# A change to a kernel

A Trainium2 kernel in Tile for eight cores. Each change is traced through the code before it is run; then its result is given, and at the end why.

## The inputs

From the reference program:

~~~python
kernel_name = 'mk_seq_postln_d2_jaxref_r8_73c77d'
~~~

The reference program's inputs, by name, type and shape, before any split over the cores:

~~~text
L0_attn_x: bfloat16 [16, 256, 128]
L0_attn_w_qkv: bfloat16 [128, 384]
L0_attn_w_out: bfloat16 [128, 128]
L0_ffn_gate_w: bfloat16 [128, 8]
L0_ffn_gate_b: bfloat16 [8]
L0_ffn_w1: bfloat16 [8, 128, 256]
L0_ffn_b1: bfloat16 [8, 256]
L0_ffn_w2: bfloat16 [8, 256, 128]
L0_ffn_b2: bfloat16 [8, 128]
L1_attn_w_in: bfloat16 [384, 128]
L1_attn_b_in: bfloat16 [384]
L1_attn_w_out: bfloat16 [128, 128]
L1_attn_b_out: bfloat16 [128]
L1_ffn_gate_w: bfloat16 [15, 128]
L1_ffn_fc1_w: bfloat16 [15, 256, 128]
L1_ffn_fc1_b: bfloat16 [15, 256]
L1_ffn_geglu_mult: bfloat16 [15, 128]
L1_ffn_fc2_w: bfloat16 [15, 128, 128]
L1_ffn_fc2_b: bfloat16 [15, 128]
L1_ffn_s_fc1_w: bfloat16 [512, 128]
L1_ffn_s_fc1_b: bfloat16 [512]
L1_ffn_s_geglu_mult: bfloat16 [256]
L1_ffn_s_fc2_w: bfloat16 [128, 256]
L1_ffn_s_fc2_b: bfloat16 [128]
~~~

## The kernel

This version passes the check below. Lines that stand in the diff are not repeated here, as marked.

~~~python
import numpy as np
import ml_dtypes
from concourse import mybir
from concourse.libnrt import PhysicalAddress
from concourse.replica_groups import get_dma_mask_from_physical, logical_to_physical_core_id
AF = mybir.ActivationFunctionType
OP = mybir.AluOpType
AX = mybir.AxisListType
BF = mybir.dt.bfloat16
F32 = mybir.dt.float32
SH8 = ("core_a", "core_b", "hbm")
EPS = 1e-5
OFFSET_B = 8.0
NOSYNC = mybir.DependencyInfo(mybir.DependencyClass.NoSync, mybir.DependencyReason.DATA)
SCALE = 1.0 / np.sqrt(8.0)
def input_shard_spec():
    return {"L0_attn_x": (SH8, None, None)}
def _constants():
# ... lines 19 to 25 stand in the diff
    p = np.arange(128)
# ... lines 27 to 37 stand in the diff
        o += v.shape[1]
    arr = np.concatenate(list(parts.values()), 1).astype(ml_dtypes.bfloat16)
    return arr, off
def kernel(tc, ins, outs):
    nc = tc.nc
    with tc.sbuf_pool(name="wt", bufs=1) as wt, tc.sbuf_pool(name="act", bufs=1) as ab, \
            tc.sbuf_pool(name="work", bufs=3) as wk, tc.psum_pool(name="ps", bufs=1) as ps:
        _body(tc, nc, ins, outs, wt, ab, wk, ps)
def _body(tc, nc, ins, outs, wt, ab, wk, ps):
# ... lines 47 to 110 stand in the diff
        mean = wk.tile([128, 32], F32, name="mean", tag="mean")
        nc.vector.tensor_reduce(mean[0:rows, 0:groups], src, axis=AX.X, op=OP.add)
        nc.vector.tensor_scalar(mean[0:rows, 0:groups], mean[0:rows, 0:groups], 1.0 / 128, None, op0=OP.mult)
# ... lines 114 to 131 stand in the diff
        nc.gpsimd.memset(vz[s][:], 0.0)
    def layer_norm_t(acc, s, name, vtag):
        sq = wk.tile([128, 256], BF, name="sq", tag="sq")
        nc.scalar.activation(sq[:], acc, AF.Square)
        var = psm("var") if vtag is None else vtag
        mm(var[:, 256:512], lhsT=K("avg"), rhs=sq[:], start=True, stop=True, skip_group_check=True)
        yield 0.6
        rstd = wk.tile([128, 256], F32, name="rstd", tag="rstd")
# ... lines 140 to 155 stand in the diff
            nc.vector.tensor_copy(kt[:], qk[:, 256:512])
            nc.scalar.activation(qt[:], qk[:, 0:256], AF.Copy)
        else:
            nc.vector.tensor_scalar(kt[:], qk[:, 256:512], bk, None, op0=OP.add)
            nc.scalar.activation(qt[:], qk[:, 0:256], AF.Identity, bias=bq)
        yield 0.5
        kz = [ab.tile([128, 256], BF, name=f"kz{layer}{s}{j}") for j in range(4)]
        def mkkz(j):
            nc.vector.tensor_scalar(kz[j][:], kt[:], hmask[:, j:j + 1], None, op0=OP.mult)
        mkkz(0)
        yield 0.3
        vp = psm("vp")
        for kb in range(2):
            mm(vp[:, kb * 128:(kb + 1) * 128], lhsT=x[:, kb * 128:(kb + 1) * 128], rhs=wv, start=True, stop=True)
        vzt = vz[s]
        dst = vzt[:].rearrange("p k c -> p (k c)").rearrange("p (a b) -> p a b", b=128)
        def mkvz(j):
            nc.vector.tensor_copy(dst[:, :, 40 * j:40 * j + 8],
                                  vp[:, 0:256].rearrange("p (a j d) -> p a j d", j=4, d=8)[:, :, j, :])
        oz = ps.tile([128, 512], F32, name="oz", tag="oz", bufs=1)
        firsts = []
        def scores(j):
            pts = []
            for half in range(2):
                st = ps.tile([128, 2, 512], F32, name="st", tag="S", bufs=2)
# ... lines 181 to 191 stand in the diff
                       rhs=qt[32 * g:32 * g + 32, 256 - kbw[1]:256],
                       start=not causal, stop=True, tile_position=(32 * g, 0), skip_group_check=True)
                pt = wk.tile([128, 2, 512], BF, name="pt", tag=f"pt{s}", bufs=4)
                nc.scalar.activation(pt[:, :, 0:wid], st[:, :, 0:wid], AF.Exp, scale=SCALE)
                pts.append(pt)
                yield 0.7 if causal else 0.95
            return pts
        def pv(j, pts):
            for kb in ((0, 1) if j == 0 else (1, 0)):
                q0 = 256 - kbw[kb]
                c0 = 0 if kb == 0 else 256
                for o in (1, 0):
                    for g in range(4):
                        lhs = vzt[:, kb, g * 128 + 32 * j:g * 128 + 32 * j + 32] if o == 0 else K("onesz", 32 * j, 32 * j + 32)
                        m_ = mm(oz[32 * g:32 * g + 32, 256 * o + q0:256 * o + 256], lhsT=lhs,
                                rhs=pts[g // 2][:, g % 2, c0:c0 + kbw[kb]],
                                start=(j == 0 and kb == 0 and o == 1), stop=(j == 3 and kb == 0),
                                tile_position=(0, 32 * g), skip_group_check=True)
                        if j == 0 and kb == 0:
                            if o == 1:
                                firsts.append(m_)
                            else:
                                tc.add_manual_dep(m_.ins, firsts[g].ins.name, NOSYNC, reason="group start first")
        prev = None
        for j in range(4):
            pts = yield from scores(j)
            if j < 3:
                mkkz(j + 1)
            mkvz(j)
            if prev is not None:
                pv(j - 1, prev)
# ... lines 223 to 239 stand in the diff
    def route(layer, s, gw, gb, E, topk):
        x = xt[s]
        lp = psm("lp")
# ... lines 243 to 249 stand in the diff
        m8 = wk.tile([128, 2, 8], F32, name="m8", tag="m8")
        for k in range(2):
            nc.vector.max(m8[:, k, :], lg[:, k, :])
# ... lines 253 to 259 stand in the diff
        z = wk.tile([128, 2], F32, name="z", tag="z")
        nc.vector.tensor_reduce(z[:], ex[:], axis=AX.X, op=OP.add)
        nc.vector.tensor_tensor(ek[:], ek[:], ex[:], op=OP.mult)
        yield 0.5
        if layer == 1:
            s3 = wk.tile([128, 2], F32, name="s3", tag="s3")
            nc.vector.tensor_reduce(s3[:], ek[:], axis=AX.X, op=OP.add)
# ... lines 267 to 275 stand in the diff
        cp = psm("cp", BF)
        for k in range(2):
            nc.tensor.transpose(cp[0:R, k * 128:(k + 1) * 128], cb[:, k, 0:R], K("eye"))
        ct = ab.tile([16, 256], BF, name=f"ct{layer}{s}")
        nc.vector.tensor_copy(ct[0:R, :], cp[0:R, 0:256])
        yield 0.5
        return ct
    def bcast_comb(layer, s, ct, E):
        row = ab.tile([1, E, 256], BF, name=f"row{layer}{s}")
        nc.sync.dma_start(out=row[0:1, :, :], in_=ct[0:E, :])
        cbb = ab.tile([128, E, 256], BF, name=f"cbb{layer}{s}")
        nc.gpsimd.partition_broadcast(cbb[:].rearrange("p e t -> p (e t)"), row[0:1, :, :].rearrange("o e t -> o (e t)"))
        return cbb
    def ffn0(s):
# ... lines 290 to 453 stand in the diff
        cbb = bcast_comb(1, s, ct, 15)
        fin[s] = (ct, cbb, x)
    def stream(s):
        yield from attn0(s)
        yield from ffn0(s)
        yield from attn1(s)
        yield from route1(s)
        if s == 0:
            yield 4.0
            yield from values(s)
    def drive(gens):
        live = [[t, n, g] for n, (t, g) in enumerate(gens)]
        while live:
            live.sort(key=lambda v: (v[0], v[1]))
            try:
                live[0][0] += next(live[0][2])
# ... lines 470 to 480 stand in the diff
            rank = arm.logical % 8
            root = PhysicalAddress.from_phys(logical_to_physical_core_id(arm.logical - rank, arm.node_id_4), arm.pa.node_id)
            if rank:
                for s in range(2):
                    cc.remote_dma(every[s][:, rank - 1, :], mine[:, 2 * s:2 * s + 2, :].rearrange("p k d -> p (k d)"),
                                  remote_sem=cc.sems[s], pid=root.pnc, routing_id=root.rid,
                                  dma_engine_mask=get_dma_mask_from_physical(arm.pa.phys, root.phys))
            else:
                cc.wait_entry_barrier(synchronizes=[every[0][:], every[1][:]])
                total = 0
                for r in range(1, 8):
                    src = logical_to_physical_core_id(arm.logical + r, arm.node_id_4)
                    total += bin(get_dma_mask_from_physical(src, arm.pa.phys)).count("1")
                for s in range(2):
                    cc.wait_inc(cc.sems[s], total, acquire=[every[s][:]])
    nc.sync.dma_start(out=out_v[:, 0, :, :, :].rearrange("p b k d -> p (b k) d"), in_=mine[:])
    for s in range(2):
        for k in range(2):
            nc.sync.dma_start(out=out_v[:, 1:8, s, k, :], in_=every[s][:, :, k * 128:(k + 1) * 128])
~~~

## The check

Each version is built for the chip and then run in the instruction-level simulator with its race detector on. The run must end, and the outputs must be finite and agree with the reference within bounds. A version can fail by a data race, a semaphore race, a deadlock, NaN or inf, wrong values, a read of memory that it has not written, or a refusal by the build. The simulator fills memory that was never written with NaN and refuses most reads of bytes that still belong to an earlier tile. Tile gives a tile its slot at its first write; tiles of one tag take their slots in the order in which the code first writes them, while other ready work may be reordered; a deadlock over slots is found when the kernel is built.

## Change 1, to the kernel above

~~~diff
--- before.py
+++ after.py
@@ -19,7 +19,6 @@
     eye = np.eye(128)
     cen = eye - 1.0 / 128
     avg = np.full((128, 128), 1.0 / 128)
-    ones = np.ones((128, 256))
     onesz = np.zeros((128, 4, 32))
     for j in range(4):
         onesz[:, j, 8 * j:8 * j + 8] = 1.0
@@ -27,11 +26,7 @@
     hmask = np.stack([((p // 8) % 4 == j).astype(float) for j in range(4)], 1)
     hmask = np.concatenate([hmask, np.zeros((128, 28))], 1)
     mt = np.where(p[None, :] > p[:, None], -1e30, 0.0)
-    i0i = np.concatenate([eye, np.zeros((128, 128)), eye], 1)
-    sel = np.zeros((128, 8, 128))
-    for e in range(8):
-        sel[e, e, :] = 1.0
-    parts = dict(sel=sel.reshape(128, 1024), eye=eye, cen=cen, avg=avg, ones=ones, onesz=onesz.reshape(128, 128), hmask=hmask, mt=mt, i0i=i0i)
+    parts = dict(eye=eye, eye2=eye, cen=cen, avg=avg, onesz=onesz.reshape(128, 128), hmask=hmask, mt=mt)
     off, o = {}, 0
     for k, v in parts.items():
         off[k] = (o, o + v.shape[1])
@@ -47,64 +42,59 @@
     mm = nc.tensor.matmul
     arr, off = _constants()
     ctab = nc.inline_tensor(arr, name="ctab")
+    xtt = wt.tile([128, 512], BF, name="xtt")
+    nc.sync.dma_start_transpose(out=xtt[:], in_=ins["L0_attn_x"][:].rearrange("b t d -> (b t) d"))
+    const = wt.tile([128, arr.shape[1]], BF, name="const")
+    nc.scalar.dma_start(out=const[:], in_=ctab[:])
     nc.scalar.preload_act_table_set("natural_log_exp_and_others")
-    x_sb = wt.tile([128, 4, 128], BF, name="x_sb")
-    nc.sync.dma_start(out=x_sb[:], in_=ins["L0_attn_x"][:].rearrange("b (k p) d -> p (b k) d", p=128))
-    const = wt.tile([128, arr.shape[1]], BF, name="const")
-    nc.gpsimd.dma_start(out=const[:], in_=ctab[:])
     def K(name, a=None, b=None):
         o0, o1 = off[name]
         return const[:, o0 if a is None else o0 + a:o1 if b is None else o0 + b]
-    wqkv0 = wt.tile([128, 384], BF, name="wqkv0")
-    nc.sync.dma_start(out=wqkv0[:], in_=ins["L0_attn_w_qkv"][:])
-    wo0_raw = wt.tile([128, 128], BF, name="wo0_raw")
-    nc.sync.dma_start(out=wo0_raw[:], in_=ins["L0_attn_w_out"][:])
-    gw0 = wt.tile([128, 8], BF, name="gw0")
-    nc.sync.dma_start(out=gw0[:], in_=ins["L0_ffn_gate_w"][:])
-    gb0 = wt.tile([1, 8], BF, name="gb0")
-    nc.sync.dma_start(out=gb0[:], in_=ins["L0_ffn_gate_b"][:].rearrange("(o e) -> o e", o=1))
-    w1 = wt.tile([128, 8, 256], BF, name="w1")
-    nc.sync.dma_start(out=w1[:], in_=ins["L0_ffn_w1"][:].rearrange("e c h -> c e h"))
-    w2_raw = wt.tile([128, 8, 256], BF, name="w2_raw")
-    nc.sync.dma_start(out=w2_raw[:], in_=ins["L0_ffn_w2"][:].rearrange("e (p j) c -> p e (j c)", j=2))
-    b1 = wt.tile([128, 2048], BF, name="b1")
-    nc.gpsimd.memset(b1[:], 0.0)
-    nc.sync.dma_start(out=b1[0:1, :], in_=ins["L0_ffn_b1"][:].rearrange("(o e) h -> o (e h)", o=1))
-    b2_raw = wt.tile([8, 128], BF, name="b2_raw")
-    nc.sync.dma_start(out=b2_raw[:], in_=ins["L0_ffn_b2"][:])
-    win_raw = wt.tile([128, 3, 128], BF, name="win_raw")
-    nc.sync.dma_start(out=win_raw[:], in_=ins["L1_attn_w_in"][:].rearrange("(k p) c -> p k c", p=128))
-    bin_sb = wt.tile([128, 3], BF, name="bin_sb")
-    nc.sync.dma_start(out=bin_sb[:], in_=ins["L1_attn_b_in"][:].rearrange("(k p) -> p k", p=128))
-    wo1_raw = wt.tile([128, 128], BF, name="wo1_raw")
-    nc.sync.dma_start(out=wo1_raw[:], in_=ins["L1_attn_w_out"][:])
-    bo1_raw = wt.tile([1, 128], BF, name="bo1_raw")
-    nc.sync.dma_start(out=bo1_raw[:], in_=ins["L1_attn_b_out"][:].rearrange("(o c) -> o c", o=1))
-    gw1_raw = wt.tile([15, 128], BF, name="gw1_raw")
-    nc.sync.dma_start(out=gw1_raw[:], in_=ins["L1_ffn_gate_w"][:])
-    fc1_raw = wt.tile([128, 15, 2, 128], BF, name="fc1_raw")
-    nc.sync.dma_start(out=fc1_raw[:], in_=ins["L1_ffn_fc1_w"][:].rearrange("e (p j) d -> p e j d", j=2))
-    sfc1_raw = wt.tile([128, 4, 128], BF, name="sfc1_raw")
-    nc.sync.dma_start(out=sfc1_raw[:], in_=ins["L1_ffn_s_fc1_w"][:].rearrange("(k p) d -> p k d", p=128))
-    fc2_raw = wt.tile([128, 15, 128], BF, name="fc2_raw")
-    nc.sync.dma_start(out=fc2_raw[:], in_=ins["L1_ffn_fc2_w"][:].rearrange("e d f -> d e f"))
-    sfc2_raw = wt.tile([128, 256], BF, name="sfc2_raw")
-    nc.sync.dma_start(out=sfc2_raw[:], in_=ins["L1_ffn_s_fc2_w"][:])
-    fb = wt.tile([128, 4352], BF, name="fb")
+    def load(name, shape, src, eng=None):
+        t = wt.tile(shape, BF, name=name)
+        (eng or nc.sync).dma_start(out=t[:], in_=src)
+        return t
+    wqkv0 = load("wqkv0", [128, 384], ins["L0_attn_w_qkv"][:])
+    wo0_raw = load("wo0_raw", [128, 128], ins["L0_attn_w_out"][:])
+    w2_raw = load("w2_raw", [128, 8, 2, 128], ins["L0_ffn_w2"][:].rearrange("e (j p) c -> p e j c", j=2), nc.gpsimd)
+    rows = wt.tile([53, 128], BF, name="rows")
+    nc.sync.dma_start(out=rows[0:16, :], in_=ins["L0_ffn_b1"][:].rearrange("e (j p) -> (e j) p", j=2))
+    w1 = load("w1", [128, 8, 256], ins["L0_ffn_w1"][:].rearrange("e c h -> c e h"))
+    gw0 = load("gw0", [128, 8], ins["L0_ffn_gate_w"][:])
+    gb0 = load("gb0", [1, 8], ins["L0_ffn_gate_b"][:].rearrange("(o e) -> o e", o=1))
+    b2_raw = load("b2_raw", [8, 128], ins["L0_ffn_b2"][:])
+    nc.sync.dma_start(out=rows[16:31, :], in_=ins["L1_ffn_geglu_mult"][:])
+    nc.sync.dma_start(out=rows[31:33, :], in_=ins["L1_ffn_s_geglu_mult"][:].rearrange("(k f) -> k f", k=2))
+    nc.sync.dma_start(out=rows[33:48, :], in_=ins["L1_ffn_fc1_b"][:, 0:128])
+    nc.sync.dma_start(out=rows[48:50, :], in_=ins["L1_ffn_s_fc1_b"][0:256].rearrange("(k f) -> k f", k=2))
+    nc.sync.dma_start(out=rows[50:53, :], in_=ins["L1_attn_b_in"][:].rearrange("(k p) -> k p", k=3))
+    gw1_raw = load("gw1_raw", [15, 128], ins["L1_ffn_gate_w"][:])
+    wo1_raw = load("wo1_raw", [128, 128], ins["L1_attn_w_out"][:])
+    bo1_raw = load("bo1_raw", [1, 128], ins["L1_attn_b_out"][:].rearrange("(o c) -> o c", o=1))
+    win = wt.tile([128, 384], BF, name="win")
+    nc.sync.dma_start_transpose(out=win[:], in_=ins["L1_attn_w_in"][:])
+    f2_raw = wt.tile([128, 17, 128], BF, name="f2_raw")
+    nc.sync.dma_start_transpose(out=f2_raw[:, 0:15, :].rearrange("p e d -> p (e d)"), in_=ins["L1_ffn_fc2_w"][:].rearrange("e d f -> (e d) f"))
+    for k in range(2):
+        nc.sync.dma_start_transpose(out=f2_raw[:, 15 + k, :], in_=ins["L1_ffn_s_fc2_w"][:, k * 128:(k + 1) * 128])
+    fw = wt.tile([128, 34, 128], BF, name="fw")
+    nc.sync.dma_start_transpose(out=fw[:, 0:30, :].rearrange("p e f -> p (e f)"), in_=ins["L1_ffn_fc1_w"][:].rearrange("e f d -> (e f) d"))
+    nc.sync.dma_start_transpose(out=fw[:, 30:34, :].rearrange("p e f -> p (e f)"), in_=ins["L1_ffn_s_fc1_w"][:])
+    fb = wt.tile([128, 17, 128], BF, name="fb")
     nc.gpsimd.memset(fb[:], 0.0)
-    nc.sync.dma_start(out=fb[0:1, 0:3840], in_=ins["L1_ffn_fc1_b"][:].rearrange("(o e) h -> o (e h)", o=1))
-    nc.sync.dma_start(out=fb[0:1, 3840:4352], in_=ins["L1_ffn_s_fc1_b"][:].rearrange("(o h) -> o h", o=1))
-    gm_raw = wt.tile([17, 128], BF, name="gm_raw")
-    nc.sync.dma_start(out=gm_raw[0:15, :], in_=ins["L1_ffn_geglu_mult"][:])
-    nc.sync.dma_start(out=gm_raw[15:17, :], in_=ins["L1_ffn_s_geglu_mult"][:].rearrange("(k f) -> k f", k=2))
-    fb2_raw = wt.tile([16, 128], BF, name="fb2_raw")
-    nc.sync.dma_start(out=fb2_raw[0:15, :], in_=ins["L1_ffn_fc2_b"][:])
-    nc.sync.dma_start(out=fb2_raw[15:16, :], in_=ins["L1_ffn_s_fc2_b"][:].rearrange("(o c) -> o c", o=1))
-    every = [ab.tile([128, 7, 256], BF, name=f"every{s}") for s in range(2)]
-    for s in range(2):
-        nc.gpsimd.memset(every[s][:], 0.0)
+    nc.sync.dma_start(out=fb[0:1, 0:15, :], in_=ins["L1_ffn_fc1_b"][:, 128:256].rearrange("(o e) f -> o e f", o=1))
+    nc.sync.dma_start(out=fb[0:1, 15:17, :], in_=ins["L1_ffn_s_fc1_b"][256:512].rearrange("(o k f) -> o k f", o=1, k=2))
+    fb2 = wt.tile([16, 128], BF, name="fb2")
+    nc.sync.dma_start(out=fb2[0:15, :], in_=ins["L1_ffn_fc2_b"][:])
+    nc.sync.dma_start(out=fb2[15:16, :], in_=ins["L1_ffn_s_fc2_b"][:].rearrange("(o c) -> o c", o=1))
     eps_t = wt.tile([128, 1], F32, name="eps_t")
-    nc.gpsimd.memset(eps_t[:], EPS)
+    nc.vector.memset(eps_t[:], EPS)
+    ones = wt.tile([128, 256], BF, name="ones")
+    nc.vector.memset(ones[:], 1.0)
+    b1m = wt.tile([128, 128], BF, name="b1m")
+    nc.vector.memset(b1m[:], 0.0)
+    bo1 = wt.tile([128, 128], BF, name="bo1")
+    nc.vector.memset(bo1[:], 0.0)
     def psm(name, dt=F32, tag="m", bufs=2):
         return ps.tile([128, 512 if dt == F32 else 1024], dt, name=name, tag=tag, bufs=bufs)
     def center_rows(dst, src, rows, groups, eng):
@@ -114,18 +104,15 @@
         eng.tensor_tensor(dst, src, mean[0:rows, 0:groups].unsqueeze(2).broadcast_to([rows, groups, 128]), op=OP.subtract)
     hmask = wt.tile([128, 4], F32, name="hmask")
     nc.vector.tensor_copy(hmask[:], K("hmask", 0, 4))
-    zero_row = wt.tile([1, 128], BF, name="zero_row")
-    nc.gpsimd.memset(zero_row[:], 0.0)
-    warm = wt.tile([128, 128], BF, name="warm")
-    nc.gpsimd.partition_broadcast(warm[:], zero_row[:])
-    xt = {}
     mine = ab.tile([128, 4, 128], BF, name="mine")
-    def load_xt(s):
-        pt = psm("pt", BF)
-        for k in range(2):
-            nc.tensor.transpose(pt[:, k * 128:(k + 1) * 128], x_sb[:, 2 * s + k, :], K("eye"))
-        xt[s] = ab.tile([128, 256], BF, name=f"xt0_{s}")
-        nc.vector.tensor_copy(xt[s][:], pt[:, 0:256])
+    every = [ab.tile([128, 7, 256], BF, name=f"every{s}") for s in range(2)]
+    xt = {s: xtt[:, s * 256:(s + 1) * 256] for s in range(2)}
+    cbt = {}
+    for layer in range(2):
+        for s in range(2):
+            cbt[layer, s] = wt.tile([128, 2, 16], BF, name=f"cb{layer}{s}")
+            nc.vector.memset(cbt[layer, s][:], 1.0)
+    flags = wt.tile([128, 4], F32, name="flags")
     vz = {}
     for s in range(2):
         vz[s] = wt.tile([128, 2, 512], BF, name=f"vz{s}")
@@ -140,16 +127,17 @@
         nc.scalar.activation(rstd[:], var[:, 256:512], AF.Ln, bias=eps_t[:])
         nc.scalar.activation(rstd[:], rstd[:], AF.Exp, scale=-0.5)
         yield 0.8
-        xt[s] = ab.tile([128, 256], BF, name=name)
-        nc.vector.tensor_tensor(xt[s][:], acc, rstd[:], op=OP.mult)
+        xn = ab.tile([128, 256], BF, name=name)
+        nc.vector.tensor_tensor(xn[:], acc, rstd[:], op=OP.mult)
+        xt[s] = xn[:]
         yield 0.4
     def attention(layer, s, wq, wk_, wv, bq, bk, wout, bout):
         causal = layer == 0
         kbw = [256, 128] if causal else [256, 256]
         x = xt[s]
         qk = psm("qk")
-        mm(qk[:, 256:512], lhsT=wk_, rhs=x[:], start=True, stop=True)
-        mm(qk[:, 0:256], lhsT=wq, rhs=x[:], start=True, stop=True)
+        mm(qk[:, 256:512], lhsT=wk_, rhs=x, start=True, stop=True)
+        mm(qk[:, 0:256], lhsT=wq, rhs=x, start=True, stop=True)
         qt = ab.tile([128, 256], BF, name=f"qt{layer}{s}")
         kt = ab.tile([128, 256], BF, name=f"kt{layer}{s}")
         if bq is None:
@@ -181,11 +169,12 @@
                 wid = sum(kbw)
                 if causal:
                     for i in range(2):
-                        mm(st[:, i, 0:384], lhsT=K("mt"), rhs=K("i0i"), start=True, stop=False)
+                        mm(st[:, i, :].rearrange("p (a b) -> p a b", b=128)[:, 0:3:2, :], lhsT=K("mt"), rhs=const[:, 0:256],
+                           start=True, stop=False)
                 for i in range(2):
                     g = half * 2 + i
                     mm(st[:, i, 0:256], lhsT=kz[j][32 * g:32 * g + 32, 0:128], rhs=qt[32 * g:32 * g + 32, :],
-                       start=not causal, stop=True, tile_position=(32 * g, 0))
+                       start=not causal, stop=True, tile_position=(32 * g, 0), skip_group_check=True)
                 for i in range(2):
                     g = half * 2 + i
                     mm(st[:, i, 256:wid], lhsT=kz[j][32 * g:32 * g + 32, 128:256],
@@ -223,17 +212,18 @@
             prev = pts
         pv(3, prev)
         yield 0.3
+        lz = wk.tile([128, 256], F32, name="lz", tag="lz")
         rz = wk.tile([128, 256], F32, name="rz", tag="rz")
-        nc.scalar.activation(rz[:], oz[:, 256:512], AF.Ln, scale=2.0 ** -32)
-        nc.scalar.activation(rz[:], rz[:], AF.Exp, scale=-1.0)
+        nc.scalar.activation(lz[:], oz[:, 256:512], AF.Ln, scale=2.0 ** -32)
+        nc.scalar.activation(rz[:], lz[:], AF.Exp, scale=-1.0)
         yield 0.9
         ot = ab.tile([128, 256], BF, name=f"ot{layer}{s}")
         nc.vector.scalar_tensor_tensor(ot[:], oz[:, 0:256], 2.0 ** -32, rz[:], op0=OP.mult, op1=OP.mult)
         yield 0.5
         acc = ps.tile([128, 512], F32, name="acc2", tag="oz", bufs=1)
-        mm(acc[:, 0:256], lhsT=K("cen"), rhs=x[:], start=True, stop=False)
+        mm(acc[:, 0:256], lhsT=K("cen"), rhs=x, start=True, stop=False)
         if bout is not None:
-            mm(acc[:, 0:256], lhsT=bout, rhs=K("ones"), start=False, stop=False)
+            mm(acc[:, 0:256], lhsT=bout, rhs=ones[:], start=False, stop=False)
         mm(acc[:, 0:256], lhsT=wout, rhs=ot[:], start=False, stop=True)
         yield 0.2
         yield from layer_norm_t(acc[:, 0:256], s, f"xa{layer}{s}", acc)
@@ -243,7 +233,7 @@
         for k in range(2):
             mm(lp[:, k * E:(k + 1) * E], lhsT=x[:, k * 128:(k + 1) * 128], rhs=gw, start=True, stop=gb is None)
             if gb is not None:
-                mm(lp[:, k * E:(k + 1) * E], lhsT=K("ones", 0, 128)[0:1, :], rhs=gb, start=False, stop=True)
+                mm(lp[:, k * E:(k + 1) * E], lhsT=ones[0:1, 0:128], rhs=gb, start=False, stop=True)
         lg = wk.tile([128, 2, E], F32, name="lg", tag="lg")
         nc.vector.tensor_copy(lg[:], lp[:, 0:2 * E].rearrange("p (k e) -> p k e", k=2))
         yield 0.3
@@ -253,7 +243,7 @@
         yield 0.3
         ex = wk.tile([128, 2, E], F32, name="ex", tag="ex")
         nc.vector.tensor_tensor(ex[:], lg[:], m8[:, :, 0:1].broadcast_to([128, 2, E]), op=OP.subtract)
-        nc.scalar.activation(ex[:], ex[:], AF.Exp)
+        last_exp.append(nc.scalar.activation(ex[:], ex[:], AF.Exp))
         yield 0.4
         ek = wk.tile([128, 2, E], F32, name="ek", tag="ek")
         nc.vector.tensor_tensor(ek[:], lg[:], m8[:, :, topk - 1:topk].broadcast_to([128, 2, E]), op=OP.is_ge)
@@ -267,9 +257,7 @@
             nc.vector.scalar_tensor_tensor(z[:], z[:], 1e-20, s3[:], op0=OP.mult, op1=OP.add)
         rz = wk.tile([128, 2], F32, name="rzr", tag="rzr")
         nc.vector.reciprocal(rz[:], z[:])
-        cb = wk.tile([128, 2, 16], BF, name="cb", tag="cb")
-        if layer == 1:
-            nc.gpsimd.memset(cb[:, :, 15:16], 1.0)
+        cb = cbt[layer, s]
         nc.vector.tensor_tensor(cb[:, :, 0:E], ek[:], rz[:].unsqueeze(2).broadcast_to([128, 2, E]), op=OP.mult)
         yield 0.6
         R = E if layer == 0 else 16
@@ -290,164 +278,164 @@
         x = xt[s]
         ct = yield from route(0, s, gw0[:], gb0[:], 8, 2)
         acc = ps.tile([128, 512], F32, name="acc", tag="acc", bufs=1)
-        mm(acc[:, 0:256], lhsT=K("cen"), rhs=x[:], start=True, stop=False)
-        cbs = None
+        mm(acc[:, 0:256], lhsT=K("cen"), rhs=x, start=True, stop=False)
+        cbs = ab.tile([128, 8, 256], BF, name=f"cbs{s}")
+        for h in range(2):
+            cbp = ps.tile([128, 2, 512], F32, name="cbp", tag="S", bufs=2)
+            for i in range(4):
+                e = h * 4 + i
+                mm(cbp[:, i // 2, (i % 2) * 256:(i % 2 + 1) * 256], lhsT=K("eye", e, e + 1)[0:8, :].broadcast_to([8, 128]), rhs=ct[0:8, :],
+                   start=True, stop=True)
+            nc.scalar.activation(cbs[:, h * 4:h * 4 + 4, :].rearrange("p e t -> p (e t)"),
+                                 cbp[:].rearrange("p a b -> p (a b)"), AF.Copy)
+            yield 0.9
+        def down(e, h):
+            for j in range(2):
+                mm(acc[:, 0:256], lhsT=w2[:, e, j, :], rhs=h[:, j, :], start=False, stop=False)
+        prev = None
         for e in range(8):
-            if e % 2 == 0:
-                cbp = psm("cbp")
-                for i in range(2):
-                    mm(cbp[:, i * 256:(i + 1) * 256], lhsT=K("sel", (e + i) * 128, (e + i + 1) * 128)[0:8, :], rhs=ct[0:8, :],
-                       start=True, stop=True)
-                cbs = wk.tile([128, 2, 256], BF, name="cbs", tag="cbs")
-                nc.scalar.activation(cbs[:].rearrange("p e t -> p (e t)"), cbp[:], AF.Copy)
             zp = psm("zp")
             for j in range(2):
-                mm(zp[:, j * 256:(j + 1) * 256], lhsT=w1[:, e, j::2], rhs=x[:], start=True, stop=False)
-                mm(zp[:, j * 256:(j + 1) * 256], lhsT=b1[:, e * 256 + j:(e + 1) * 256:2], rhs=K("ones"), start=False, stop=True)
+                mm(zp[:, j * 256:(j + 1) * 256], lhsT=w1[:, e, j * 128:(j + 1) * 128], rhs=x, start=True, stop=True)
             h = wk.tile([128, 2, 256], BF, name="h", tag="h")
-            nc.vector.scalar_tensor_tensor(h[:], zp[:].rearrange("p (j t) -> p j t", j=2), 0.0,
-                                           cbs[:, e % 2:e % 2 + 1, :].broadcast_to([128, 2, 256]), op0=OP.max, op1=OP.mult)
             for j in range(2):
-                mm(acc[:, 0:256], lhsT=w2[:, e, j * 128:(j + 1) * 128], rhs=h[:, j, :], start=False, stop=False)
+                nc.vector.scalar_tensor_tensor(h[:, j, :], zp[:, j * 256:(j + 1) * 256], nb1[:, 2 * e + j:2 * e + j + 1],
+                                               cbs[:, e, :], op0=OP.max, op1=OP.mult)
+            if prev is not None:
+                down(e - 1, prev)
+            prev = h
             yield 0.75
+        down(7, prev)
         mm(acc[:, 0:256], lhsT=b2c[:], rhs=ct[0:8, :], start=False, stop=True)
         yield from layer_norm_t(acc[:, 0:256], s, f"xf0{s}", acc)
     UNITS = [(2 * u, 2 * u + 1) for u in range(8)] + [(16,)]
-    def lin(o, b, part, x):
-        mm(o, lhsT=fw[:, b, 1 - part, :], rhs=x[:], start=True, stop=False)
-        c0 = b * 256 + (1 - part) * 128 if b < 15 else 3840 + (1 - part) * 256 + (b - 15) * 128
-        mm(o, lhsT=fb[:, c0:c0 + 128], rhs=K("ones"), start=False, stop=True)
+    def fblk(b, gate):
+        return fw[:, 2 * b + gate, :] if b < 15 else fw[:, 30 + 2 * gate + b - 15, :]
     av = [ab.tile([128, 17, 256], BF, name=f"av{s}") for s in range(2)]
     fin = {}
+    def weigh(dst, src, b, s):
+        if b < 15:
+            nc.vector.scalar_tensor_tensor(dst, src, cols[:, 33 + b:34 + b], fin[s][1][:, b, :], op0=OP.add, op1=OP.mult)
+        else:
+            nc.vector.tensor_scalar(dst, src, cols[:, 33 + b:34 + b], None, op0=OP.add)
     def values(s):
-        ct, cbb, x = fin[s]
+        x = fin[s][2]
         for un in UNITS:
-            n = len(un) * 256
             xp = psm("xp")
             for i, b in enumerate(un):
-                lin(xp[:, i * 256:(i + 1) * 256], b, 1, x)
-            tv = av[s][:, un[0]:un[0] + len(un), :].rearrange("p b t -> p (b t)")
-            nw = sum(1 for b in un if b < 15) * 256
-            if nw:
-                nc.vector.tensor_tensor(tv[:, 0:nw], xp[:, 0:nw],
-                                        cbb[:, un[0]:un[0] + nw // 256, :].rearrange("p b t -> p (b t)"), op=OP.mult)
-            if nw < n:
-                nc.vector.tensor_copy(tv[:, nw:n], xp[:, nw:n])
+                mm(xp[:, i * 256:(i + 1) * 256], lhsT=fblk(b, 0), rhs=x, start=True, stop=True)
+            for i, b in enumerate(un):
+                weigh(av[s][:, b, :], xp[:, i * 256:(i + 1) * 256], b, s)
             yield 0.75
+    last_exp = []
     def gelus(s, early):
         ct, cbb, x = fin[s]
-        for un in UNITS:
+        y = ps.tile([128, 512], F32, name="y", tag="acc" if s == 0 else "oz", bufs=1)
+        def fc2(un):
+            for b in un:
+                for k in range(2):
+                    ts = slice(k * 128, (k + 1) * 128)
+                    mm(y[:, ts], lhsT=av[s][:, b, ts], rhs=f2[:, b, :], start=False, stop=b == 16, skip_group_check=True)
+        for k in range(2):
+            ts = slice(k * 128, (k + 1) * 128)
+            mm(y[:, ts], lhsT=x[:, ts], rhs=K("eye"), start=k == 0, stop=False, skip_group_check=True)
+            mm(y[:, ts], lhsT=ct[:, ts], rhs=fb2[:], start=False, stop=False, skip_group_check=True)
+        prev = None
+        for n_, un in enumerate(UNITS):
             n = len(un) * 256
             gx = ps.tile([128, 2, 512], F32, name="gx", tag="S", bufs=2)
             for i, b in enumerate(un):
-                lin(gx[:, 0, i * 256:(i + 1) * 256], b, 0, x)
+                o = gx[:, 0, i * 256:(i + 1) * 256]
+                mm(o, lhsT=fblk(b, 1), rhs=x, start=True, stop=False)
+                mm(o, lhsT=fb[:, b, :], rhs=ones[:], start=False, stop=True)
                 if not early:
-                    lin(gx[:, 1, i * 256:(i + 1) * 256], b, 1, x)
-            ge = wk.tile([128, 512], BF, name="ge", tag="ge")
-            nc.scalar.activation(ge[:, 0:n], gx[:, 0, 0:n], AF.Gelu)
+                    mm(gx[:, 1, i * 256:(i + 1) * 256], lhsT=fblk(b, 0), rhs=x, start=True, stop=True)
+            ge = wk.tile([128, 512], BF, name="ge", tag="ge", bufs=4)
+            gi = nc.scalar.activation(ge[:, 0:n], gx[:, 0, 0:n], AF.Gelu)
+            if s == 0:
+                for ex in last_exp:
+                    tc.add_manual_dep(gi.ins, ex.ins.name, NOSYNC, reason="one activation table switch")
             tv = av[s][:, un[0]:un[0] + len(un), :].rearrange("p b t -> p (b t)")
-            nc.vector.tensor_tensor(tv, tv if early else gx[:, 1, 0:n], ge[:, 0:n], op=OP.mult)
-            yield 0.5
-        if not early:
-            for un in UNITS[:8]:
-                nw = sum(1 for b in un if b < 15)
-                wv = av[s][:, un[0]:un[0] + nw, :].rearrange("p b t -> p (b t)")
-                nc.vector.tensor_tensor(wv, wv, cbb[:, un[0]:un[0] + nw, :].rearrange("p b t -> p (b t)"), op=OP.mult)
-        y = ps.tile([128, 512], F32, name="y", tag="acc" if s == 0 else "oz", bufs=1)
-        for k in range(2):
-            o = y[:, k * 128:(k + 1) * 128]
-            ts = slice(k * 128, (k + 1) * 128)
-            mm(o, lhsT=x[:, ts], rhs=K("cen"), start=True, stop=False)
-            mm(o, lhsT=ct[:, ts], rhs=fb2c[:], start=False, stop=False)
-            for b in range(17):
-                mm(o, lhsT=av[s][:, b, ts], rhs=f2[:, b, :], start=False, stop=b == 16)
-        fin[s] = y
-    def final(s):
-        y = fin[s]
-        ss = wk.tile([128, 2], F32, name="ss", tag="ss")
-        junk = wk.tile([128, 128], BF, name="junk", tag="junk")
-        for k in range(2):
-            nc.scalar.activation(junk[:], y[:, k * 128:(k + 1) * 128], AF.Square, accum_out=ss[:, k:k + 1])
-        rs = wk.tile([128, 2], F32, name="rs", tag="rs")
-        nc.scalar.activation(rs[:], ss[:], AF.Sqrt, scale=1.0 / 128, bias=eps_t[:])
-        nc.vector.reciprocal(rs[:], rs[:])
-        for k in range(2):
-            nc.vector.tensor_scalar(mine[:, 2 * s + k, :], y[:, k * 128:(k + 1) * 128], rs[:, k:k + 1], None, op0=OP.mult)
-    for s in range(2):
-        load_xt(s)
+            if early:
+                nc.vector.tensor_tensor(tv, tv, ge[:, 0:n], op=OP.mult)
+            else:
+                for i, b in enumerate(un):
+                    nc.vector.scalar_tensor_tensor(av[s][:, b, :], gx[:, 1, i * 256:(i + 1) * 256], cols[:, 33 + b:34 + b],
+                                                   ge[:, i * 256:(i + 1) * 256], op0=OP.add, op1=OP.mult)
+                nw = sum(1 for b in un if b < 15) * 256
+                if nw:
+                    nc.vector.tensor_tensor(tv[:, 0:nw], tv[:, 0:nw],
+                                            cbb[:, un[0]:un[0] + nw // 256, :].rearrange("p b t -> p (b t)"), op=OP.mult)
+            if prev is not None:
+                fc2(prev)
+            prev = un
+        fc2(prev)
+        return y
+    def final(s, y):
+        st6 = wk.tile([128, 2, 6], F32, name="st6", tag="st6")
+        mv = wk.tile([128, 2, 2], F32, name="mv", tag="mv")
+        rs = wk.tile([128, 2, 1], F32, name="rs", tag="rs")
+        for k in range(2):
+            nc.vector.bn_stats(st6[:, k, :], y[:, k * 128:(k + 1) * 128])
+        for k in range(2):
+            nc.vector.bn_aggr(mv[:, k, :], st6[:, k, :])
+        nc.gpsimd.tensor_scalar(rs[:], mv[:, :, 1:2], EPS, -0.5, op0=OP.add, op1=OP.pow)
+        for k in range(2):
+            nc.vector.tensor_scalar(mine[:, 2 * s + k, :], y[:, k * 128:(k + 1) * 128], mv[:, k, 0:1], rs[:, k, :],
+                                    op0=OP.subtract, op1=OP.mult)
     wo0 = wt.tile([128, 128], BF, name="wo0")
-    w2 = wt.tile([128, 8, 256], BF, name="w2")
+    w2 = wt.tile([128, 8, 2, 128], BF, name="w2")
     b2c = wt.tile([8, 128], BF, name="b2c")
-    win = wt.tile([128, 3, 128], BF, name="win")
+    b2f = wt.tile([8, 128], F32, name="b2f")
+    cols = wt.tile([128, 53], F32, name="cols")
+    nb1 = wt.tile([128, 16], F32, name="nb1")
+    bv = wt.tile([128, 1], BF, name="bv")
     gw1 = wt.tile([128, 15], BF, name="gw1")
-    bin_f = wt.tile([128, 3], F32, name="bin_f")
     wo1 = wt.tile([128, 128], BF, name="wo1")
     bo1c = wt.tile([1, 128], F32, name="bo1c")
-    bo1 = wt.tile([128, 128], BF, name="bo1")
-    gm = wt.tile([128, 17], F32, name="gm")
-    fw = wt.tile([128, 17, 2, 128], BF, name="fw")
     f2 = wt.tile([128, 17, 128], BF, name="f2")
-    fb2c = wt.tile([16, 128], BF, name="fb2c")
     def prep():
         center_rows(wo0[:].unsqueeze(1), wo0_raw[:].unsqueeze(1), 128, 1, nc.vector)
         yield 1.5
-        for h in range(4):
-            center_rows(w2[:, 2 * h:2 * h + 2, :].rearrange("p e (j c) -> p (e j) c", c=128),
-                        w2_raw[:, 2 * h:2 * h + 2, :].rearrange("p e (j c) -> p (e j) c", c=128), 128, 4, nc.vector)
+        for h in range(2):
+            center_rows(w2[:, 4 * h:4 * h + 4, :, :].rearrange("p e j c -> p (e j) c"),
+                        w2_raw[:, 4 * h:4 * h + 4, :, :].rearrange("p e j c -> p (e j) c"), 128, 8, nc.gpsimd)
             yield 1.2
-        center_rows(b2c[:].unsqueeze(1), b2_raw[:].unsqueeze(1), 8, 1, nc.vector)
+        pp = psm("pp", BF)
+        nc.tensor.transpose(pp[:, 0:53], rows[:], K("eye")[0:53, 0:53])
+        nc.tensor.transpose(pp[:, 64:79], gw1_raw[:], K("eye")[0:15, 0:15])
+        nc.vector.tensor_copy(cols[:], pp[:, 0:53])
+        nc.vector.tensor_scalar(nb1[:], pp[:, 0:16], -1.0, None, op0=OP.mult)
+        nc.vector.tensor_copy(gw1[:], pp[:, 64:79])
+        nc.vector.tensor_copy(bv[:], pp[:, 52:53])
+        for j in range(2):
+            nc.vector.tensor_copy(b1m[:, j * 8:j * 8 + 120:17], cols[:, j:j + 15:2])
         yield 2.0
-        pp = psm("pp", BF)
-        for k in range(3):
-            nc.tensor.transpose(pp[:, k * 128:(k + 1) * 128], win_raw[:, k, :], K("eye"))
-        nc.tensor.transpose(pp[:, 384:399], gw1_raw[:], K("eye")[0:15, 0:15])
-        nc.tensor.transpose(pp[:, 400:417], gm_raw[:], K("eye")[0:17, 0:17])
-        nc.vector.tensor_copy(win[:].rearrange("p k c -> p (k c)"), pp[:, 0:384])
-        nc.vector.tensor_copy(gw1[:], pp[:, 384:399])
-        nc.vector.tensor_copy(gm[:], pp[:, 400:417])
-        nc.vector.tensor_copy(bin_f[:], bin_sb[:])
-        yield 1.5
+        center_rows(b2f[:].unsqueeze(1), b2_raw[:].unsqueeze(1), 8, 1, nc.vector)
+        pb2 = psm("pb2")
+        for i in range(16):
+            mm(pb2[0:8, 0:128], lhsT=b1m[:, i * 8:i * 8 + 8], rhs=w2[:, i // 2, i % 2, :], start=i == 0, stop=i == 15)
+        nc.vector.tensor_tensor(b2c[:], pb2[0:8, 0:128], b2f[:], op=OP.add)
+        yield 2.0
         pw = psm("pw")
         mm(pw[:, 0:128], lhsT=wo1_raw[:], rhs=K("cen"), start=True, stop=True)
         nc.vector.tensor_copy(wo1[:], pw[:, 0:128])
         center_rows(bo1c[:].unsqueeze(1), bo1_raw[:].unsqueeze(1), 1, 1, nc.vector)
         pb = psm("pb")
-        mm(pb[0:1, 0:128], lhsT=bin_sb[:, 2:3], rhs=wo1[:], start=True, stop=True)
+        mm(pb[0:1, 0:128], lhsT=bv[:], rhs=wo1[:], start=True, stop=True)
         nc.vector.tensor_tensor(bo1[0:1, :], pb[0:1, 0:128], bo1c[:], op=OP.add)
         yield 1.5
-        center_rows(fb2c[:].unsqueeze(1), fb2_raw[:].unsqueeze(1), 16, 1, nc.vector)
-        yield 1.0
-        for e0 in range(0, 15, 4):
-            n = min(4, 15 - e0)
-            pf = psm("pf", BF)
-            for e in range(n):
-                for j in range(2):
-                    nc.tensor.transpose(pf[:, (e * 2 + j) * 128:(e * 2 + j + 1) * 128], fc1_raw[:, e0 + e, j, :], K("eye"))
-            for j in range(2):
-                nc.vector.tensor_copy(fw[:, e0:e0 + n, :, j::2],
-                                      pf[:, 0:n * 256].rearrange("p (e j h f) -> p e j h f", j=2, h=2, f=64)[:, :, j, :, :])
-            yield 3.0
-        pf = psm("pf", BF)
-        for k in range(4):
-            nc.tensor.transpose(pf[:, k * 128:(k + 1) * 128], sfc1_raw[:, k, :], K("eye"))
-        nc.vector.tensor_copy(fw[:, 15:17, :, :].rearrange("p b h f -> p h b f"),
-                              pf[:, 0:512].rearrange("p (h b f) -> p h b f", h=2, b=2))
-        yield 2.0
-        for b0 in range(0, 17, 4):
-            n = min(4, 17 - b0)
-            pf2 = psm("pf2")
-            for i in range(n):
-                b = b0 + i
-                src = fc2_raw[:, b, :] if b < 15 else sfc2_raw[:, (b - 15) * 128:(b - 14) * 128]
-                mm(pf2[:, i * 128:(i + 1) * 128], lhsT=src, rhs=K("cen"), start=True, stop=True)
-            nc.vector.tensor_tensor(f2[:, b0:b0 + n, :], pf2[:, 0:n * 128].rearrange("p (b d) -> p b d", d=128),
-                                    gm[:, b0:b0 + n].unsqueeze(2).broadcast_to([128, n, 128]), op=OP.mult)
-            yield 1.5
-    nc.gpsimd.memset(bo1[:], 0.0)
+        nc.gpsimd.tensor_tensor(f2[:], f2_raw[:], cols[:, 16:33].unsqueeze(2).broadcast_to([128, 17, 128]), op=OP.mult)
+        for s in range(2):
+            nc.gpsimd.memset(every[s][:], 0.0)
+        zero_row = wt.tile([1, 128], BF, name="zero_row")
+        nc.gpsimd.memset(zero_row[:], 0.0)
+        warm = wt.tile([128, 128], BF, name="warm")
+        nc.gpsimd.partition_broadcast(warm[:], zero_row[:])
     def attn0(s):
         return attention(0, s, wqkv0[:, 0:128], wqkv0[:, 128:256], wqkv0[:, 256:384], None, None, wo0[:], None)
     def attn1(s):
-        return attention(1, s, win[:, 0, :], win[:, 1, :], win[:, 2, :], bin_f[:, 0:1], bin_f[:, 1:2], wo1[:], bo1[:])
+        return attention(1, s, win[:, 0:128], win[:, 128:256], win[:, 256:384], cols[:, 50:51], cols[:, 51:52], wo1[:], bo1[:])
     def route1(s):
         x = xt[s]
         ct = yield from route(1, s, gw1[:], None, 15, 3)
@@ -470,11 +458,10 @@
             except StopIteration:
                 live.pop(0)
     drive([(0.0, stream(0)), (OFFSET_B, stream(1)), (1.0, prep())])
-    for s in range(2):
-        for _ in gelus(s, s == 0):
-            pass
-    for s in range(2):
-        final(s)
+    ya = gelus(0, True)
+    final(0, ya)
+    yb = gelus(1, False)
+    final(1, yb)
     out_v = outs[0][:].rearrange("(r b) (k p) d -> p r b k d", b=2, p=128)
     with tc.collective(replica_groups=[list(range(8))], shared_outs=[every[0][:], every[1][:]], sems=2) as cc:
         for arm in tc.SwitchCoreId([mybir.EngineType.Pool], n=256):
~~~

### Trace

1. Hunks in order.
   - Constants: `sel`, `ones` and `i0i` go, and `eye2` is added after `eye`.
   - Loads: `dma_start_transpose` fills `xtt`, `win`, `f2_raw` and `fw`. Biases gather in `rows` [53,128]. `ones`, `b1m`, `bo1` and `eps_t` are memset.
   - `load_xt` goes, `xt[s]` becomes an access pattern, and `cbt` and `flags` are new.
   - Layer norm and attention use `x` directly. The mask matmul writes a strided PSUM output. `lz` is split from `rz`.
   - Route: `last_exp`, `ones` and `cbt`.
   - `ffn0`: `cbs` goes through tag `S`, and the bias moves into `nb1` and `b2c`.
   - `values`, `gelus` and `final` are rewritten: `y` is accumulated per unit, then `bn_stats`.
   - `prep` is rewritten. The tail calls `gelus(0, True)` as a plain function.

2. Removed names: does any use of `K("sel")`, `K("ones")` or `K("i0i")` remain? The `sel` use is replaced by a broadcast `eye` column, the `ones` uses by the tile, and `i0i` by `const[:, 0:256]`. With `eye` at 0:128 and `eye2` at 128:256, that slice is two identities. `flags` is never written or read, so it never takes a slot.

3. Transposed loads, by layout.
   - `xtt` is [128,512] from 512 rows, and stream s takes columns 256s to 256s+255.
   - `fw[:, 0:30, :]` takes 15·256 = 3840 rows. Block 2b holds rows 0..127 of expert b and block 2b+1 the rest.
   - `fblk(b, 0)` is the value half. The old code used index `1 - part`, with part 1 for values, so this agrees.
   - Shared blocks: `30 + 2 * gate + b - 15` gives 30, 31 for values and 32, 33 for gates, as in the old (h b f) order.
   - `f2_raw` becomes [f, d] per expert.

   All elements are two-byte and row counts are multiples of 16. Could two transpose streams corrupt each other? The Trainium skill warns of this for streams on different queues. All of these are on `nc.sync`, one stream, and Tile also keeps transposes apart from the collective.

4. `rows`: are all 53 partitions written before the transpose? The spans are 0:16, 16:31, 31:33, 33:48, 48:50 and 50:53, with no gap. The transposes land in bf16 columns 0:53 and 64:79. The half-word after an odd count is column 53 or 79, which nobody reads. `cols[:, 33 + b]` for b=0..16 is 33..49; multipliers are 16:33; q, k, v biases are 50, 51, 52.

5. The causal mask. The output `[:, 0:3:2, :]` covers columns 0:128 and 256:384, that is 256 columns against 256 in `rhs`. Columns 128:256 are now untouched. Does the score matmul with `start=not causal`, False here, add to stale data there? The Trainium skill states that the first matmul's flag clears the bits of the whole 2 KiB bank in the written quadrants, and that a later matmul overwrites where the bit is clear. So 0:128 and 256:384 add to the mask and 128:256 is overwritten. The score output 0:256 overlaps the mask's 0:128, and the second score block overlaps 256:384, so both stay behind the mask. The two row tiles write banks i=0 and i=1 separately. No NaN arises.

6. `ffn0` arithmetic. relu(z+b1) = max(z, -b1) + b1. `nb1` supplies -b1, and the remainder must reach `b2c`. For i=2e+j the nonzero column of `b1m[:, i*8:i*8+8]` is 16e+8j+e = 17e+8j. The slice for j=0 gives 0, 17, …, 119 (eight), and for j=1 gives 8, …, 127 (eight). The source `cols[:, j:j+15:2]` has eight. `pb2` therefore holds b1·w2 per expert, with `w2` already centred. The rows of `ct` weight it, matching `cbs`. `cbp` places four experts over two banks in order, 1024 values, as ACT copies them. `down(e - 1, prev)` covers 0..6 and `down(7, prev)` the last.

7. Program order of `prep`. It starts at 1.0 and writes `wo0`; `w2` is written at 2.5 and 3.7, `cols` and `nb1` at 4.9, `b2c` at 6.9, `bo1` at 8.9, and `f2` and `every` at 10.4. Stream 0's printed attention yields sum to about 10.1, with `wout` used near 8.1. `ffn0` comes after route. `cols[:, 50:51]` is needed only in layer 1. No read precedes its write.

8. Slots. PSUM is `m` 2 + `S` 4 + `oz` 1 + `acc` 1 = 8 banks. `cbp` adds short-lived `S` tiles: its matmuls need only `ct`, and one ACT copy releases each. Could stream 1's `acc`, near 20.7, block stream 0's last use near 21.9? Stream 0's `var` matmul is issued near 20.5, before it, and the rest is ACT and DVE work, so no cycle forms. `y` takes `acc` and `oz` after all stream uses. The new dependency puts Gelu behind routing exponentials that need no Gelu output.

9. `y` accumulation. Only k=0 starts; k=1's identity matmul writes columns 128:256 without a start. Could it be issued before k=0 and then lose its bits? k=0 comes first in code, both write one bank of `y`, where Tile gives two TensorE instructions queue order, and `y` gets its slot at that write. The Trainium skill says PSUM writes land in issue order. Then k=1 finds clear bits and overwrites, and later matmuls add. No explicit edge is printed between the two, and none is needed.

10. Units in `gelus`. For (14,15), `nw`=256 weights only block 14; for (16,), `nw`=0. The shared bias is added in both branches. The gate pair starts and finishes its group for i=0 before i=1's start; its second matmul's operands `fb` and `ones` were ready long before. With no `yield` left, `gelus` returns `y`.

11. `final`. Uncentred `x`, `fb2` and `f2` are legitimate because `mv[:, k, 0:1]` is subtracted. The stats read 128 PSUM columns into six values. GpSimd reads `mv`, which is SBUF, so the PSUM ban is not touched. Whether that engine takes `OP.pow` the Trainium skill does not say. Variance plus `EPS` to -0.5 equals the former root and reciprocal.

12. Route column 15: `cbt` is memset to 1.0 and only 0:E is overwritten, so the shared weight stays 1.0. Each (layer, s) has its own tile. The `every` memsets still precede the collective, whose barrier synchronizes them.

13. Weighing: no certain fault was found. The riskiest new access is k=1 of `y` without its own start, closed by `start=k == 0` being first in code on the same bank of `y`. The new operand forms, the strided matmul output and `pow`, carry some build risk. The forecast is a pass.

Verdict before the run: it passes the check (chance of passing: 76 in 100).

### Result

The version was refused by the build.

~~~text
AssertionError: tensor_scalar on nc.gpsimd: op0=add and op1=pow must each be one of bypass, add, subtract, mult, max, min, is_equal, is_gt, is_ge, is_le, is_lt, the Pool engine's TENSOR_SCALAR op set (neuron-cc: NCC_IXCG966 "Instruction engine check failed (Pool)"; a bit-vector op pair is a Vector-engine-only form there, NCC_IBIR766). not_equal and the bit-vector ops run on nc.vector.tensor_scalar; divide, pow, mod and abs_max on neither engine's tensor_scalar
~~~

## Trying a fix

The message names a `tensor_scalar` on `nc.gpsimd` with `op0=add` and `op1=pow`. The only such line is in `final`: `nc.gpsimd.tensor_scalar(rs[:], mv[:, :, 1:2], EPS, -0.5, op0=OP.add, op1=OP.pow)`, which the change added. `pow` is outside the Pool engine's `TENSOR_SCALAR` op set, and the message says that neither engine's `tensor_scalar` takes it, so moving the line to `nc.vector` would not help. Step 11 left this open. The refusal comes at `final(0, ya)`, when the line is first traced. A repair must supply 1/sqrt(variance + `EPS`) in `rs` by allowed instructions. The replaced code did this with a Sqrt activation biased by `eps_t` and a Vector reciprocal. Here the variance is already a mean, so no 1/128 scale is needed. No other printed line uses `pow`.

~~~diff
--- before.py
+++ after.py
@@ -380,5 +380,6 @@
         for k in range(2):
             nc.vector.bn_aggr(mv[:, k, :], st6[:, k, :])
-        nc.gpsimd.tensor_scalar(rs[:], mv[:, :, 1:2], EPS, -0.5, op0=OP.add, op1=OP.pow)
+        nc.scalar.activation(rs[:], mv[:, :, 1:2], AF.Sqrt, bias=eps_t[:])
+        nc.vector.reciprocal(rs[:], rs[:])
         for k in range(2):
             nc.vector.tensor_scalar(mine[:, 2 * s + k, :], y[:, k * 128:(k + 1) * 128], mv[:, k, 0:1], rs[:, k, :],
~~~

Sqrt with `eps_t` as bias and the in-place reciprocal both stood in the passing kernel, and `rs` keeps its shape [128, 2, 1]. No PSUM or SBUF tile is added. Sqrt needs another activation table between the two Gelu runs, which changes no value. The refusal hid the tracing of `gelus(1, False)` and `final(1, yb)`, the slot check and the whole simulation, so a second fault may still appear. The arithmetic found sound in steps 5, 6 and 12 favours a pass. Chance of passing: 70 in 100.

The patched version stopped with an error in the simulator.

~~~text
concourse.bass_interp.WorkerFailure: Worker process crashed during simulation: 1 (exit code 1), 2 (exit code 1), 3 (exit code 1), 4 (exit code 1), 5 (exit code 1), 6 (exit code 1), 7 (exit code 1), 8 (exit code 1)
Worker 1 raised RuntimeError: Attempt to read from psum tensor st_209 but that data is in the middle of an accumulation group.
(The other workers' errors are in this exception's `raised`, and on stderr.)
~~~

### A second try, on top of the first

The first fault is gone: the build passed, and the simulator shows a second one that it hid. All eight workers crashed; only Worker 1's text is given, a read of `st_209` in the middle of an accumulation group. With `causal`, the mask matmul opens a group in each bank of `st` with `start=True, stop=False` and no skip. Before the change the score over 0:256 closed it with a checked `stop=True`. The change added `skip_group_check=True` there, because columns 128:256 are now outside the mask. The score over 256:wid was skipped already, so likely no stop is recorded before the `AF.Exp` read. A checked stop is needed inside the group. Columns 256:384 lie wholly in the strided mask, so dropping the skip there closes it.

~~~diff
--- before.py
+++ after.py
@@ -180,5 +180,5 @@
                     mm(st[:, i, 256:wid], lhsT=kz[j][32 * g:32 * g + 32, 128:256],
                        rhs=qt[32 * g:32 * g + 32, 256 - kbw[1]:256],
-                       start=not causal, stop=True, tile_position=(32 * g, 0), skip_group_check=True)
+                       start=not causal, stop=True, tile_position=(32 * g, 0))
                 pt = wk.tile([128, 2, 512], BF, name="pt", tag=f"pt{s}", bufs=4)
                 nc.scalar.activation(pt[:, :, 0:wid], st[:, :, 0:wid], AF.Exp, scale=SCALE)
~~~

The second score now carries a checked stop on columns that the mask started. The old kernel's one checked stop over 0:256 also freed 256:384 for the read, so closing seems to go by bank. Both scores still overlap the mask and stay behind it, and no value changes. In layer 1 each checked score starts and stops by itself. The risks are a tracker that goes by start column, and a later fault in `y` or the final tail. Chance of passing: 66 in 100.

The patched version passed the check.

The run confirms that Sqrt with `reciprocal` builds and agrees in value, and that the checked second score ends the refused read; the patched version was not run on a chip. The first edit cures the build's refusal, giving up `pow` on GpSimd and perhaps the single activation table switch. The second restores group bookkeeping: its operands, `start` and `stop` are unchanged, so it only quiets the read check. That closing goes by bank is not proven.

## Why change 1 failed

The build judges an instruction's form while it is traced, before any schedule or value matters, and the deciding rule is the engine's own op set for `tensor_scalar`. The passing kernel never asked for `pow`: it took the root with `AF.Sqrt` on ScalarE and then `nc.vector.reciprocal`.

The second fault has a different rule: the simulator refuses a read of PSUM while a group opened by a checked start has no stop that its tracking counts. The two runs show that a `stop=True` on matmuls with `skip_group_check=True` did not end this group, and that one checked stop on columns 256:384 did. The flag left the values alone: as step 5 found, the bits decide add or overwrite, and the Trainium skill says that the last-matmul flag has no observable effect on hardware. The old checked score over 0:256 had protected the read.

On a chip. The build refuses this version, so no program exists and nothing reaches a chip.

The trace in hindsight. Step 11 reached the line, left open whether GpSimd takes `OP.pow`, and went on to the arithmetic, which was right. The false conclusion is step 13's forecast of a pass: it carried the open question only as "some build risk", although the replaced code gave no precedent for `pow`.

Step 5 was right about the bits and the order of the writes, but it did not ask what the added `skip_group_check=True` does to the group that the mask opens with `stop=False`. The second run answered that.

Step 13 ranked the missing start on `y`'s k=1 as the riskiest access. Both edits leave those matmuls alone and the patched version passed, so step 9's reasoning about cleared bits stands. The strided mask output, which step 13 counted as build risk, also stayed as it was.

To carry over. When a change moves arithmetic to GpSimd or joins two operations in one `tensor_scalar`, check each op against that engine's accepted set for that instruction; `pow` is refused in `tensor_scalar` on both Pool and Vector. When a change adds `skip_group_check=True`, check that every group with a checked start still gets a checked stop before it is read; this is the simulator's bookkeeping, since the hardware allows a synchronised read of a partial sum.
